# A change to a kernel

A Trainium2 kernel in raw Bass. Each change is traced through the code before it is run; then its result is given, and at the end why.

## The inputs

The reference program's inputs, by name, type and shape:

~~~text
r_feat_index: int32 [512, 39]
L0_rec_feat_value: float32 [512, 39]
L0_rec_emb_table: float32 [125000, 16]
L0_rec_linear_w: float32 [624, 1]
L0_rec_linear_b: float32 [1]
L0_rec_conv_w1: float32 [128, 39, 39]
L0_rec_conv_b1: float32 [128]
L0_rec_conv_w2: float32 [128, 64, 39]
L0_rec_conv_b2: float32 [128]
L0_rec_deep_w1: float32 [624, 400]
L0_rec_deep_b1: float32 [400]
L0_rec_bn_g1: float32 [400]
L0_rec_bn_b1: float32 [400]
L0_rec_deep_w2: float32 [400, 400]
L0_rec_deep_b2: float32 [400]
L0_rec_bn_g2: float32 [400]
L0_rec_bn_b2: float32 [400]
L0_rec_out_w: float32 [593, 1]
L0_rec_out_b: float32 [1]
~~~

## The kernel

This version passes the check below.

~~~python
import concourse.bass as bass
from concourse import mybir
from contextlib import ExitStack
BATCH, FIELDS, DIM, VOCAB = 512, 39, 16, 125000
H1, H2 = 128, 128
NEXT = H1 // 2
HIDDEN = 400
BN_EPS = 1e-5
ROWS = 64
BLOCKS = BATCH // ROWS
TOK = DIM * ROWS
BANK = 512
CHUNKS = TOK // BANK
HALF_F = (FIELDS + 1) // 2
FLAT_FIELDS = [7, 7, 6]
FLAT_ROWS = [DIM * n for n in FLAT_FIELDS]
FLAT_TILES = [(q, half, DIM * min(n, FIELDS - HALF_F * half - 7 * q))
              for half in range(2) for q, n in enumerate(FLAT_FIELDS)]
OFFSETS = [[3 * t + 1, 3 * t + 2, 3 * t + 3] for t in range(6)] + [[0, 19]]
L1_TILES = len(OFFSETS)
L2_PAIRS = FIELDS // 2
TAIL = L2_PAIRS
L2_TILES = L2_PAIRS + 1
HID_K = 100
HID_T = HIDDEN // HID_K
HIGH_AT = 64
STACK = HIGH_AT + FIELDS
STEADY_X = [0, 2, 7, 9, 12, 14, 17]
X_AT = {0: [4, 6, 8, 10, 15, 17, 19], 1: [0, 3, 9, 11, 13, 15, 17], BLOCKS - 2: [0, 2, 4, 6, 8, 10, 12], BLOCKS - 1: []}
P_AT = {0: [(21, 18), (24, TAIL)], BLOCKS - 3: [], BLOCKS - 2: [],
        BLOCKS - 1: [(1, TAIL), (3, 18), (5, 17), (7, 16), (9, 15), (11, 14), (13, 13), (15, 12)]}
STEADY_P = [(20, 18), (23, TAIL)]
T_AT = {0: 13, 1: 7}
STEADY_T = 5
DVE_LOW = {-1: [], 0: [24], BLOCKS - 3: [26], BLOCKS - 2: [26], BLOCKS - 1: [1]}
POOL_LOW = {-1: [], 0: [], BLOCKS - 3: [1, 3, 5, 8, 10, 12, 15, 17, 20, 22, 24],
            BLOCKS - 2: [1, 3, 5, 7, 9, 11, 13, 15, 17, 19, 21, 23, 25], BLOCKS - 1: [0, 2, 4, 6, 8, 10, 12, 14, 16]}
STEADY_DVE_LOW = [23]
STEADY_POOL_LOW = [1, 4, 6, 10, 13, 16, 19, 22]
def order_of(j):
    if j < 0:
        return [('x', 0, t) for t in range(L1_TILES)]
    xs, ps = X_AT.get(j, STEADY_X), dict(P_AT.get(j, STEADY_P))
    loaded = iter([t for t in range(L2_TILES) if t not in ps.values()])
    tiles = []
    for n in range((L1_TILES if j < BLOCKS - 1 else 0) + L2_TILES):
        if n in xs:
            tiles.append(('x', j + 1, xs.index(n)))
        elif n in ps:
            tiles.append(('p', j, ps[n]))
        else:
            tiles.append(('d', j, next(loaded)))
    return tiles
SEQ, AT, WHERE = [], {}, []
for _j in range(-1, BLOCKS):
    for _n, _tile in enumerate(order_of(_j)):
        AT[_j, _n] = len(SEQ)
        SEQ.append(_tile)
        WHERE.append((_j, _n))
INDEX = {tile: s for s, tile in enumerate(SEQ)}
LAST_X = [INDEX['x', j, L1_TILES - 1] for j in range(BLOCKS)]
FIRST_X = [INDEX['x', j, 0] for j in range(BLOCKS)]
L2_OF = [[s for s, tile in enumerate(SEQ) if tile[0] in 'pd' and tile[1] == j] for j in range(BLOCKS)]
RING, PLACED_RING, HIGH_RING, LOW_RING = 9, 3, 6, 5
DVE_SPLITS = [s for s, (j, n) in enumerate(WHERE) if n in DVE_LOW.get(j, STEADY_DVE_LOW)]
POOL_SPLITS = [s for s, (j, n) in enumerate(WHERE) if n in POOL_LOW.get(j, STEADY_POOL_LOW)]
SPLITS = sorted(DVE_SPLITS + POOL_SPLITS)
LOADED = [s for s, tile in enumerate(SEQ) if tile[0] == 'd']
PLACED = [s for s, tile in enumerate(SEQ) if tile[0] in 'xp']
COPIED = [s for s, tile in enumerate(SEQ) if tile[0] == 'p']
PUT2_FROM = 2 * min(t for kind, _, t in SEQ if kind == 'p')
assert all(s in DVE_SPLITS for s, tile in enumerate(SEQ) if tile[2] == TAIL)
assert not set(DVE_SPLITS) & set(POOL_SPLITS)
def rows_of(s):
    kind, _, t = SEQ[s]
    return FIELDS * len(OFFSETS[t]) if kind == 'x' else 128
def is_tail(s):
    return SEQ[s][0] != 'x' and SEQ[s][2] == TAIL
def build(nc, idx, emb, lin_w, lin_b, w1a, w1b, b1, w2, b2, dw1, db1, g1, be1, dw2, db2, g2, be2,
          ow_lin, ow_hi, ow_h2, ow_y, ob, out):
    F32, F32R, I32 = mybir.dt.float32, mybir.dt.float32r, mybir.dt.int32
    ALU, ACT, AX = mybir.AluOpType, mybir.ActivationFunctionType, mybir.AxisListType
    xs = nc.dram_tensor("xs_scratch", [BLOCKS * FIELDS, TOK], F32).ap()
    def xs_rows(row, n, row_stride):
        return bass.AP(xs.tensor, row * TOK, [[row_stride * TOK, n], [1, TOK]])
    ctx = ExitStack()
    with ctx:
        def sb(name, shape, dt=F32):
            return ctx.enter_context(nc.sbuf_tensor(name, shape, dt))
        def ps(name, shape, dt=F32):
            return ctx.enter_context(nc.psum_tensor(name, shape, dt))
        def sem(name):
            return ctx.enter_context(nc.semaphore(name))
        idx_raw = sb("idx_raw", [128, BLOCKS, HALF_F], I32)
        idx_wrap = sb("idx_wrap", [128, BLOCKS, HALF_F], F32)
        idx_all = sb("idx_all", [128, BLOCKS, HALF_F], I32)
        G = sb("G", [128, 2, HALF_F * DIM])
        ident = sb("ident", [128, 128])
        flatT = sb("flatT", [FLAT_ROWS[0], len(FLAT_FIELDS), 2, BATCH])
        xT = sb("xT", [FLAT_ROWS[0], len(FLAT_FIELDS), 2, ROWS])
        ring = sb("ring", [128, RING, TOK])
        placed = sb("placed", [128, PLACED_RING, TOK])
        zh = sb("zh", [128, HIGH_RING, TOK], F32R)
        zl = sb("zl", [128, LOW_RING, TOK], F32R)
        xa = sb("xa", [3 * FIELDS, 2, TOK])
        x2 = sb("x2", [STACK, TOK])
        stack = sb("stack", [STACK, 3, TOK], F32R)
        w1b_sb = ring[0:3 * FIELDS, 0, 0:L1_TILES * H1].rearrange("p (t o) -> p t o", t=L1_TILES)
        eye2 = sb("eye2", [STACK, 2 * FIELDS], F32R)
        put1 = sb("put1", [STACK, L1_TILES, 128], F32R)
        put2 = sb("put2", [STACK, 2 * L2_TILES - PUT2_FROM, NEXT], F32R)
        hi = sb("hi", [128, TOK])
        h2s = sb("h2s", [128, TOK])
        hi_sum = sb("hi_sum", [128, BATCH])
        h2_sum = sb("h2_sum", [128, BATCH])
        w2s = sb("w2s", [128, L2_TILES, H2])
        w1s = sb("w1s", [3 * FIELDS, L1_TILES, H1])
        w1h = sb("w1h", [3 * FIELDS, L1_TILES, H1], F32R)
        w1l = sb("w1l", [3 * FIELDS, L1_TILES, H1], F32R)
        w2h = sb("w2h", [128, L2_TILES, H2], F32R)
        w2l = sb("w2l", [128, L2_TILES, H2], F32R)
        b1_sb = sb("b1_sb", [H1, 1])
        b1_dup = sb("b1_dup", [128, 1])
        b2_sb = sb("b2_sb", [H2, 1])
        dw1_sb = sb("dw1_sb", [FLAT_ROWS[0], len(FLAT_TILES), HIDDEN + 1])
        vec = sb("vec", [HID_K, 6, HID_T])
        lb_sb = sb("lb_sb", [HID_K + 1, 1])
        def pre(t):
            return (x2[0:HID_K, :] if t < 2 else xa[0:HID_K, (BLOCKS - 2) % 2, :])[:, BATCH * (t % 2):BATCH * (t % 2 + 1)]
        flat_room = flatT[:, :, :, :].rearrange("p q h b -> p (q h b)")
        act = flat_room[0:HID_K + 1, 0:HID_T * BATCH].rearrange("p (t b) -> p t b", t=HID_T)
        dw2_rooms = [xa[0:HID_K, (BLOCKS - 1) % 2, 0:2 * HIDDEN].rearrange("p (t o) -> p t o", t=2),
                     flat_room[0:HID_K, HID_T * BATCH:HID_T * BATCH + 2 * HIDDEN].rearrange("p (t o) -> p t o", t=2)]
        stats = sb("stats", [HID_K, HID_T, 6])
        mv = sb("mv", [HID_K, HID_T, 2])
        bn = sb("bn", [HID_K, 8, HID_T])
        scale = sb("scale", [HID_K, 2, HID_T])
        shift = sb("shift", [HID_K, 2, HID_T])
        ow_hi_sb = sb("ow_hi_sb", [128, 1])
        ow_h2_sb = sb("ow_h2_sb", [H2, 1])
        ow_y_sb = sb("ow_y_sb", [HID_K + 1, HID_T])
        ob_sb = sb("ob_sb", [1, 1])
        res = sb("res", [1, BATCH])
        p_n = [ps("p_n0", [128, TOK]), ps("p_n1", [128, TOK])]
        p_h2 = ps("p_h2", [H2, TOK])
        p_x = ps("p_x", [128, TOK])
        s_idx = sem("s_idx")
        s_clamp = sem("s_clamp")
        s_w = sem("s_w")
        s_small = sem("s_small")
        s_ident = sem("s_ident")
        s_gather = [sem("s_gather0"), sem("s_gather1")]
        s_zero = sem("s_zero")
        s_sym = sem("s_sym")
        s_eye = sem("s_eye")
        s_put = sem("s_put")
        s_wh = sem("s_wh")
        s_wl = sem("s_wl")
        s_tp = sem("s_tp")
        s_x = sem("s_x")
        s_te = sem("s_te")
        s_xs = sem("s_xs")
        s_x2 = sem("s_x2")
        s_xa = sem("s_xa")
        s_high_x = sem("s_high_x")
        s_low_x = sem("s_low_x")
        s_load = [sem(f"s_load{r}") for r in range(RING)]
        s_place = sem("s_place")
        s_copy = sem("s_copy")
        s_z = sem("s_z")
        s_zh = sem("s_zh")
        s_low_dve = sem("s_low_dve")
        s_low_pool = sem("s_low_pool")
        s_mm = sem("s_mm")
        s_n = sem("s_n")
        s_hi = sem("s_hi")
        s_dup = sem("s_dup")
        s_hi_sum = sem("s_hi_sum")
        s_h2 = sem("s_h2")
        s_h2_sum = sem("s_h2_sum")
        s_deep = sem("s_deep")
        s_pre = sem("s_pre")
        s_bn = sem("s_bn")
        s_eps = sem("s_eps")
        s_root = sem("s_root")
        s_coef = sem("s_coef")
        s_act = sem("s_act")
        s_lin = sem("s_lin")
        s_dw2 = sem("s_dw2")
        s_acc = sem("s_acc")
        s_res = sem("s_res")
        s_out = sem("s_out")
        s_past = sem("s_past")
        def own_wait(eng, semaphore, value):
            eng.wait_ge(semaphore, value)
            eng.sem_inc(s_past, 1)
        def z_of(s):
            if SEQ[s][0] == 'd':
                return ring[0:rows_of(s), LOADED.index(s) % RING, :]
            return placed[0:rows_of(s), PLACED.index(s) % PLACED_RING, :]
        def high_of(s):
            return zh[0:rows_of(s), SPLITS.index(s) % HIGH_RING, :]
        def low_of(s):
            return zl[0:rows_of(s), SPLITS.index(s) % LOW_RING, :]
        def wait_low_room(eng, s):
            if SPLITS.index(s) >= LOW_RING:
                own_wait(eng, s_mm, SPLITS[SPLITS.index(s) - LOW_RING] + 1)
        def room_of_t(b):
            return p_n[1] if b == 1 else p_x
        def wait_used(eng, s):
            if s in DVE_SPLITS:
                own_wait(eng, s_low_dve, DVE_SPLITS.index(s) + 1)
            elif s in POOL_SPLITS:
                own_wait(eng, s_low_pool, POOL_SPLITS.index(s) + 1)
            else:
                own_wait(eng, s_mm, s + 1)
        block = ctx.enter_context(nc.Block())
        weight_parts = [(w1h[:, 0:6, :], w1l[:, 0:6, :], w1s[:, 0:6, :]),
                        (w1h[0:78, 6, :], w1l[0:78, 6, :], w1s[0:78, 6, :]),
                        (w2h[:, :, :], w2l[:, :, :], w2s[:, :, :])]
        XS_PARTS = [(0, None, 7), (1, None, 7), (2, 0, 6), (2, 1, 5)]
        XS_LANDED = 16 * len(XS_PARTS)
        XA_LANDED, X2_LANDED = 16 * 3, 16 * 2
        SMALL = 16 * (4 + 2 * len(FLAT_TILES) + 6 + 6)
        LOW_BEHIND, COPY_AHEAD = 2, 3
        S5, S6, S7 = BLOCKS - 3, BLOCKS - 2, BLOCKS - 1
        T_PE, T_ACT = {1: (-1, 3)}, {1: (-1, 3)}
        for b in range(2, BLOCKS):
            t_at = T_AT.get(b - 2, STEADY_T)
            T_PE[b], T_ACT[b] = (b - 2, t_at - 4), (b - 2, t_at)
        XA_ACT = {b: (at[0], at[1] + 5) for b, at in T_ACT.items()}
        HIGH_X_ACT = {b: (at[0], at[1] + 13) for b, at in T_ACT.items()}
        LOW_X_POOL = {b: (at[0], at[1] + 14) for b, at in T_ACT.items()}
        XA_ACT[1], HIGH_X_ACT[1] = (-1, 3), (-1, 6)
        LOW_X_DVE = (0, 0)
        HI_ACT, DUP_ACT, N_ACT = {}, {}, {}
        for b in range(1, BLOCKS):
            j, n = WHERE[LAST_X[b]]
            HI_ACT[b], DUP_ACT[b], N_ACT[b] = (j, n + 3), (j, n + 4), (j, n + 5)
        H2_ACT = {b: (b + 1, 2) for b in range(BLOCKS - 1)}
        HI_SUM = {b: (at[0], at[1] + 2) for b, at in N_ACT.items()}
        HI_SUM[0] = (0, 3)
        H2_SUM = {b: (b + 1, 5) for b in range(BLOCKS - 1)}
        DEEP1_AT = [(S5, 13), (S5, 17), (S6, 13), (S6, 17)]
        BIAS1_AT = [(S5, 20), (S5, 24), (S6, 20), (S6, 23)]
        STAT1_AT = [(S5, 22), (S5, 26), (S6, 22), (S6, 25)]
        EPS1_AT, ROOT1_AT, COEF1_AT, ACT1_AT = (S6, 25), (S6, 24), (S6, 26), (S6, 26)
        DEEP2_AT = [(S7, 1), (S7, 3), (S7, 5), (S7, 7)]
        BIAS2_AT = [(S7, 5), (S7, 7), (S7, 9), (S7, 11)]
        STAT2_AT = [(S7, 6), (S7, 8), (S7, 10), (S7, 12)]
        EPS2_AT, ROOT2_AT, COEF2_AT, ACT2_AT = (S7, 12), (S7, 12), (S7, 13), (S7, 14)
        DW2_AT = [(S6, 14), (S6, 23)]
        TOTAL_AT = (S7, 15)
        GATHERS = {}
        for b in range(3, BLOCKS):
            for f in range(HALF_F):
                GATHERS.setdefault((b - 3, 2 + 23 * f // HALF_F), []).append((b, f))
        def works_at(s, *works):
            return [work for (j, n), work in works if AT[j, 0] + n == s]
        def each(table, work):
            return [(at, lambda b=b: work(b)) for b, at in (table.items() if isinstance(table, dict) else enumerate(table))]
        def scratch_write(eng, b, parts):
            for q, half, fields in parts:
                halves = 2 if half is None else 1
                half = half or 0
                row = b * FIELDS + 7 * q + HALF_F * half
                dst = bass.AP(xs.tensor, row * TOK, [[ROWS, DIM * fields], [HALF_F * TOK, halves], [1, ROWS]])
                eng.dma_start(dst, xT[0:DIM * fields, q, half:half + halves, :]).then_inc(s_xs, 16)
        def load_x(eng, b):
            for at in (0, HIGH_AT):
                eng.dma_start(x2[at:at + FIELDS, :], xs_rows(b * FIELDS, FIELDS, 1)).then_inc(s_x2, 16)
            for g in range(3):
                eng.dma_start(xa[FIELDS * g:FIELDS * (g + 1), b % 2, :], xs_rows(b * FIELDS, FIELDS, 1)).then_inc(s_xa, 16)
        @block.sync
        def _(sp):
            sp.dma_start(idx_raw[:, :, :], idx).then_inc(s_idx, 16)
            sp.dma_start(w1s[:, 0:6, :], w1a[:, 0:6, :]).then_inc(s_w, 16)
            sp.dma_start(w1s[0:78, 6, :], w1a[0:78, 6, :]).then_inc(s_w, 16)
            sp.dma_start(w1b_sb[:, 0:6, :], w1b[:, 0:6, :]).then_inc(s_w, 16)
            sp.dma_start(w1b_sb[FIELDS:2 * FIELDS, 6, :], w1b[FIELDS:2 * FIELDS, 6, :]).then_inc(s_w, 16)
            sp.dma_start(w2s[:, 0:L2_PAIRS, :], w2[0:128 * L2_PAIRS, :].rearrange("(t p) o -> p t o", p=128)).then_inc(s_w, 16)
            for half in range(2):
                sp.dma_start(w2s[NEXT * half:NEXT * (half + 1), TAIL, :], w2[128 * L2_PAIRS:, :]).then_inc(s_w, 16)
            sp.dma_start(b1_sb[:, :], b1).then_inc(s_small, 16)
            for half in range(2):
                sp.dma_start(b1_dup[NEXT * half:NEXT * (half + 1), :], b1[0:NEXT, :]).then_inc(s_small, 16)
            sp.dma_start(b2_sb[:, :], b2).then_inc(s_small, 16)
            row = 0
            for n, (_, _, r) in enumerate(FLAT_TILES):
                sp.dma_start(dw1_sb[0:r, n, 0:HIDDEN], dw1[row:row + r, :]).then_inc(s_small, 16)
                sp.dma_start(dw1_sb[0:r, n, HIDDEN:], lin_w[row:row + r, :]).then_inc(s_small, 16)
                row += r
            for n, v in enumerate((db1, g1, be1, db2, g2, be2)):
                sp.dma_start(vec[:, n, :], v).then_inc(s_small, 16)
            sp.wait_ge(s_zero, 4)
            for dst, src in ((lb_sb[HID_K:, :], lin_b), (ow_y_sb[HID_K:, HID_T - 1:], ow_lin),
                             (ow_y_sb[0:HID_K, :], ow_y), (ow_h2_sb[:, :], ow_h2), (ob_sb[:, :], ob)):
                sp.dma_start(dst, src).then_inc(s_small, 16)
            sp.dma_start(ow_hi_sb[NEXT:128, :], ow_hi).then_inc(s_small, 16)
            own_wait(sp, s_x, len(FLAT_ROWS))
            scratch_write(sp, 0, XS_PARTS[2:])
            own_wait(sp, s_xs, XS_LANDED)
            load_x(sp, 0)
            for m, s in enumerate(LOADED):
                _, j, t = SEQ[s]
                if s == L2_OF[j][0] or LOADED[m - 1] < L2_OF[j][0]:
                    own_wait(sp, s_xs, XS_LANDED * (j + 1))
                if m == 0:
                    own_wait(sp, s_sym, 2)
                if m >= RING:
                    wait_used(sp, LOADED[m - RING])
                for half in range(2):
                    sp.dma_start(ring[NEXT * half:NEXT * (half + 1), m % RING, :],
                                 xs_rows(j * FIELDS + min(2 * t + half, FIELDS - 1), NEXT, 0)).then_inc(s_load[m % RING], 16)
            sp.wait_ge(s_res, 1)
            sp.dma_start(out.rearrange("b o -> o b"), res[:, :]).then_inc(s_out, 16)
            sp.wait_ge(s_out, 16)
        @block.gpsimd
        def _(pool):
            def gather(b, f):
                nc.gpsimd.indirect_dma_start(
                    G[:, b % 2, DIM * f:DIM * (f + 1)], None, emb[:, :],
                    bass.IndirectOffsetOnAxis(idx_all[:, b, f:f + 1], 0)).then_inc(s_gather[b % 2], 16)
            def low_x(b):
                own_wait(pool, s_high_x, b + 1)
                nc.gpsimd.tensor_tensor(stack[0:FIELDS, b % 3, :], x2[0:FIELDS, :], stack[0:FIELDS, b % 3, :].bitcast(F32),
                                        ALU.subtract).then_inc(s_low_x, 1)
            def low_part(s):
                wait_low_room(pool, s)
                own_wait(pool, s_zh, SPLITS.index(s) + 1)
                nc.gpsimd.tensor_tensor(low_of(s), z_of(s), high_of(s).bitcast(F32), ALU.subtract).then_inc(s_low_pool, 1)
            nc.gpsimd.memset(ident[:, :], 0.0).then_inc(s_ident, 1)
            pool.wait_ge(s_ident, 1)
            nc.gpsimd.affine_select(out=ident[:, :], in_=ident[:, :], compare_op=ALU.not_equal, fill=1.0,
                                    base=0, pattern=[[-1, 128]], channel_multiplier=1).then_inc(s_ident, 1)
            pool.wait_ge(s_clamp, 3)
            for b in range(2):
                for f in range(HALF_F):
                    gather(b, f)
            own_wait(pool, s_tp, 1)
            for f in range(HALF_F):
                gather(2, f)
            works = each({b: at for b, at in LOW_X_POOL.items() if b > 1}, low_x)
            for s, (j, n) in enumerate(WHERE):
                if s in POOL_SPLITS:
                    low_part(s)
                for b, f in GATHERS.get((j, n), []):
                    if f == 0:
                        own_wait(pool, s_tp, b - 1)
                    gather(b, f)
                for work in works_at(s, *works):
                    work()
        @block.vector
        def _(dve):
            dve.wait_ge(s_idx, 16)
            nc.vector.tensor_scalar(idx_wrap[:, :, :], idx_raw[:, :, :], 0.0, float(VOCAB), ALU.is_lt, ALU.mult).then_inc(s_clamp, 1)
            dve.wait_ge(s_clamp, 1)
            nc.vector.tensor_tensor(idx_wrap[:, :, :], idx_wrap[:, :, :], idx_raw[:, :, :], ALU.add).then_inc(s_clamp, 1)
            dve.wait_ge(s_clamp, 2)
            nc.vector.tensor_scalar(idx_all[:, :, :], idx_wrap[:, :, :], 0.0, float(VOCAB - 1), ALU.max, ALU.min).then_inc(s_clamp, 1)
            nc.vector.memset(w1b_sb[0:FIELDS, 6, :], 0.0).then_inc(s_zero, 1)
            nc.vector.memset(lb_sb[96:, :], 0.0).then_inc(s_zero, 1)
            nc.vector.memset(x2[:, :], 0.0).then_inc(s_zero, 1)
            nc.vector.memset(put1[:, :, :].bitcast(F32), 0.0).then_inc(s_zero, 1)
            dve.wait_ge(s_zero, 4)
            dve.wait_ge(s_ident, 2)
            for copy in range(2):
                nc.vector.tensor_copy(eye2[0:HIGH_AT, FIELDS * copy:FIELDS * (copy + 1)], ident[0:HIGH_AT, 0:FIELDS]).then_inc(s_eye, 1)
                nc.vector.tensor_copy(eye2[HIGH_AT:, FIELDS * copy:FIELDS * (copy + 1)], ident[HIGH_AT:STACK, HIGH_AT:STACK]).then_inc(s_eye, 1)
            dve.wait_ge(s_eye, 4)
            one = eye2[:, :].bitcast(F32)
            for t, offs in enumerate(OFFSETS):
                for g, off in enumerate(offs):
                    nc.vector.tensor_copy(put1[:, t, FIELDS * g:FIELDS * (g + 1)], one[:, off:off + FIELDS]).then_inc(s_put, 1)
            for f in range(PUT2_FROM, 2 * L2_TILES):
                nc.vector.tensor_copy(put2[:, f - PUT2_FROM, :], one[:, min(f, FIELDS - 1):min(f, FIELDS - 1) + 1].to_broadcast([STACK, NEXT])).then_inc(s_put, 1)
            dve.wait_ge(s_w, 7 * 16)
            nc.vector.tensor_tensor(w1s[:, 0:6, :], w1s[:, 0:6, :], w1b_sb[:, 0:6, :], ALU.add).then_inc(s_sym, 1)
            nc.vector.tensor_tensor(w1s[0:78, 6, :], w1s[0:78, 6, :], w1b_sb[0:78, 6, :], ALU.add).then_inc(s_sym, 1)
            dve.wait_ge(s_wh, 1)
            dve.wait_ge(s_sym, 2)
            for high, low, whole in weight_parts:
                last = nc.vector.tensor_tensor(low, whole, high.bitcast(F32), ALU.subtract)
            last.then_inc(s_wl, 1)
            def low_part(s):
                if is_tail(s):
                    dve.wait_ge(s_zh, SPLITS.index(s) + 1)
                    nc.vector.tensor_tensor(high_of(s)[NEXT:128, :], z_of(s)[NEXT:128, :], high_of(s)[NEXT:128, :].bitcast(F32),
                                            ALU.subtract).then_inc(s_low_dve, 1)
                else:
                    wait_low_room(dve, s)
                    dve.wait_ge(s_zh, SPLITS.index(s) + 1)
                    nc.vector.tensor_tensor(low_of(s), z_of(s), high_of(s).bitcast(F32), ALU.subtract).then_inc(s_low_dve, 1)
            def low_x(b):
                dve.wait_ge(s_high_x, b + 1)
                nc.vector.tensor_tensor(stack[0:FIELDS, b, :], x2[0:FIELDS, :], stack[0:FIELDS, b, :].bitcast(F32),
                                        ALU.subtract).then_inc(s_low_x, 1)
            def product(s):
                kind, b, t = SEQ[s]
                r = rows_of(s)
                if kind == 'd':
                    m = LOADED.index(s)
                    dve.wait_ge(s_load[m % RING], 32 * (m // RING + 1))
                    x = z_of(s)
                elif kind == 'p':
                    dve.wait_ge(s_copy, COPIED.index(s) + 1)
                    x = z_of(s)
                else:
                    a = PLACED.index(s)
                    if a >= PLACED_RING:
                        wait_used(dve, PLACED[a - PLACED_RING])
                    dve.wait_ge(s_place, a + 1)
                    x = (p_h2 if s < L1_TILES and a % 2 else p_x)[0:r, :]
                if kind == 'x':
                    dve.wait_ge(s_xa, XA_LANDED * (b + 1))
                    by = xa[0:r, b % 2, :]
                else:
                    dve.wait_ge(s_n, b + 1)
                    by = p_n[b % 2][:, :]
                nc.vector.tensor_tensor(z_of(s), by, x, ALU.mult).then_inc(s_z, 1)
            def sum_d(dst, src, b):
                return nc.vector.tensor_reduce(dst[:, ROWS * b:ROWS * (b + 1)],
                                               src.rearrange("p (d b) -> p b d", d=DIM), AX.X, ALU.add)
            def sum_h2(b):
                dve.wait_ge(s_h2, b + 1)
                sum_d(h2_sum[:, :], h2s[:, :], b).then_inc(s_h2_sum, 1)
            def sum_hi(b):
                dve.wait_ge(s_hi, b + 1)
                sum_d(hi_sum[NEXT:128, :], hi[NEXT:128, :], b).then_inc(s_hi_sum, 1)
            count = [0]
            def chain(ins):
                count[0] += 1
                ins.then_inc(s_bn, 1)
                dve.wait_ge(s_bn, count[0])
            def statistics(layer, t):
                dve.wait_ge(s_pre, layer * HID_T + t + 1)
                chain(nc.vector.bn_stats(stats[:, t, :], pre(t)))
                chain(nc.vector.bn_aggr(mv[:, t, :], stats[:, t, :]))
            def add_eps(layer):
                nc.vector.tensor_scalar(bn[:, 0, :], mv[:, :, 1], BN_EPS, None, ALU.add).then_inc(s_eps, 1)
            def coefficients(layer):
                dve.wait_ge(s_root, layer + 1)
                chain(nc.vector.reciprocal(bn[:, 2, :], bn[:, 1, :]))
                chain(nc.vector.tensor_tensor(bn[:, 3, :], bn[:, 0, :], bn[:, 2, :], ALU.mult))
                chain(nc.vector.tensor_tensor(bn[:, 4, :], bn[:, 3, :], bn[:, 1, :], ALU.add))
                chain(nc.vector.tensor_scalar(bn[:, 5, :], bn[:, 4, :], 0.5, None, ALU.mult))
                chain(nc.vector.reciprocal(bn[:, 6, :], bn[:, 5, :]))
                chain(nc.vector.tensor_tensor(scale[:, layer, :], bn[:, 6, :], vec[:, 3 * layer + 1, :], ALU.mult))
                chain(nc.vector.tensor_tensor(bn[:, 7, :], mv[:, :, 0], scale[:, layer, :], ALU.mult))
                nc.vector.tensor_tensor(shift[:, layer, :], vec[:, 3 * layer + 2, :], bn[:, 7, :], ALU.subtract).then_inc(s_coef, 1)
            works = [(LOW_X_DVE, lambda: low_x(1))] + each(HI_SUM, sum_hi) + each(H2_SUM, sum_h2)
            works += each(STAT1_AT, lambda t: statistics(0, t)) + each(STAT2_AT, lambda t: statistics(1, t))
            works += [(EPS1_AT, lambda: add_eps(0)), (COEF1_AT, lambda: (dve.wait_ge(s_small, SMALL), coefficients(0)))]
            works += [(EPS2_AT, lambda: add_eps(1)), (COEF2_AT, lambda: coefficients(1))]
            low_x(0)
            for s in range(len(SEQ)):
                product(s)
                if s - LOW_BEHIND in DVE_SPLITS:
                    low_part(s - LOW_BEHIND)
                for work in works_at(s, *works):
                    work()
            for s in range(len(SEQ) - LOW_BEHIND, len(SEQ)):
                if s in DVE_SPLITS:
                    low_part(s)
            sum_h2(BLOCKS - 1)
        @block.tensor
        def _(pe):
            def transposes(b):
                own_wait(pe, s_gather[b % 2], 16 * HALF_F * (b // 2 + 1))
                if b >= 2:
                    room_in_p_x(('t', b))
                for q, r in enumerate(FLAT_ROWS):
                    last = nc.tensor.transpose(room_of_t(b)[0:r, 128 * q:128 * (q + 1)],
                                               G[:, b % 2, FLAT_ROWS[0] * q:FLAT_ROWS[0] * q + r], ident[:, :])
                last.then_inc(s_tp, 1)
            user = [('t', 0)]
            def room_in_p_x(by):
                what, n = user[0]
                if what == 't':
                    pe.wait_ge(s_te, n + 1)
                elif what == 'tile' and n in COPIED:
                    pe.wait_ge(s_copy, COPIED.index(n) + 1)
                elif what == 'tile':
                    pe.wait_ge(s_z, n + 1)
                else:
                    pe.wait_ge(s_pre, n + 1)
                    if n == HID_T - 1:
                        pe.wait_ge(s_lin, 1)
                user[0] = by
            def place(s):
                kind, b, t = SEQ[s]
                a = PLACED.index(s)
                if kind == 'x' and t == 0:
                    pe.wait_ge(s_low_x, b + 1)
                acc = p_x
                if s < L1_TILES and a % 2:
                    acc = p_h2
                    if a >= 2:
                        pe.wait_ge(s_z, s - 1)
                elif s < L1_TILES and a:
                    pe.wait_ge(s_z, s - 1)
                    user[0] = ('tile', s)
                else:
                    room_in_p_x(('tile', s))
                put = put1[:, t, :] if kind == 'x' else put2[:, 2 * t - PUT2_FROM:2 * t - PUT2_FROM + 2, :].rearrange("p f c -> p (f c)")
                for c in range(CHUNKS):
                    last = nc.tensor.matmul(acc[:, BANK * c:BANK * (c + 1)], put, stack[:, b % 3, BANK * c:BANK * (c + 1)],
                                            start=True, stop=True)
                last.then_inc(s_place, 1)
            def contract(s):
                kind, b, t = SEQ[s]
                layer = 1 if kind == 'x' else 2
                r = rows_of(s)
                if layer == 1:
                    acc, first, final = p_n[b % 2], s == FIRST_X[b], s == LAST_X[b]
                    if first and b == 1:
                        pe.wait_ge(s_te, 2)
                    if first and b >= 2:
                        pe.wait_ge(s_z, L2_OF[b - 2][-1] + 1)
                else:
                    acc, first, final = p_h2, s == L2_OF[b][0], s == L2_OF[b][-1]
                    if first and b:
                        pe.wait_ge(s_h2, b)
                def mm(c, w, x, start=False, stop=False):
                    return nc.tensor.matmul(acc[:, BANK * c:BANK * (c + 1)], w, x[:, BANK * c:BANK * (c + 1)],
                                            start=start, stop=stop)
                if s not in SPLITS:
                    pe.wait_ge(s_z, s + 1)
                    w = (w1s if layer == 1 else w2s)[0:r, t, :]
                    for c in range(CHUNKS):
                        last = mm(c, w, z_of(s), first, final)
                else:
                    wh, wl = ((w1h, w1l) if layer == 1 else (w2h, w2l))
                    wh, wl = wh[0:r, t, :], wl[0:r, t, :]
                    high, low = high_of(s), low_of(s)
                    rest, count = (s_low_dve, DVE_SPLITS) if s in DVE_SPLITS else (s_low_pool, POOL_SPLITS)
                    if is_tail(s):
                        pe.wait_ge(rest, count.index(s) + 1)
                        for c in range(CHUNKS):
                            mm(c, wl, high, first)
                        for c in range(CHUNKS):
                            last = mm(c, wh, high, False, final)
                    else:
                        pe.wait_ge(s_zh, SPLITS.index(s) + 1)
                        for c in range(CHUNKS):
                            mm(c, wl, high, first)
                        for c in range(CHUNKS):
                            mm(c, wh, high)
                        pe.wait_ge(rest, count.index(s) + 1)
                        for c in range(CHUNKS):
                            last = mm(c, wh, low, False, final)
                last.then_inc(s_mm, 1)
            def deep(layer, t):
                n = layer * HID_T + t
                p_d = (p_x if layer == 0 else p_n[0])[:, BANK * (t % 2):BANK * (t % 2 + 1)]
                if n == 0:
                    pe.wait_ge(s_te, BLOCKS)
                    pe.wait_ge(s_small, SMALL)
                if layer == 0:
                    room_in_p_x(('deep', n))
                else:
                    pe.wait_ge(s_act, HID_T)
                    pe.wait_ge(s_lin, 1)
                    if t == 0:
                        pe.wait_ge(s_dw2, 32)
                        pe.wait_ge(s_z, L2_OF[BLOCKS - 2][-1] + 1)
                    if t >= 2:
                        pe.wait_ge(s_pre, n - 1)
                if layer == 0:
                    parts = [(dw1_sb[0:r, c, :], flatT[0:r, q, half, :]) for c, (q, half, r) in enumerate(FLAT_TILES)]
                else:
                    parts = [(dw2_rooms[c // 2][:, c % 2, :], act[0:HID_K, c, :]) for c in range(HID_T)]
                end = HIDDEN + 1 if n == HID_T - 1 else HID_K * (t + 1)
                for c, (w, x) in enumerate(parts):
                    last = nc.tensor.matmul(p_d[0:end - HID_K * t, :], w[:, HID_K * t:end], x,
                                            start=c == 0, stop=c == len(parts) - 1)
                last.then_inc(s_deep, 1)
            total = p_n[0][0:1, 0:BANK]
            def total_begin():
                pe.wait_ge(s_hi_sum, BLOCKS)
                pe.wait_ge(s_pre, 2 * HID_T)
                nc.tensor.matmul(total, ow_hi_sb[NEXT:128, :], hi_sum[NEXT:128, :], start=True, stop=False)
                pe.wait_ge(s_act, 2 * HID_T)
                for t in range(HID_T):
                    r = HID_K if t < HID_T - 1 else HID_K + 1
                    nc.tensor.matmul(total, ow_y_sb[0:r, t:t + 1], act[0:r, t, :], start=False, stop=False)
            pe.wait_ge(s_ident, 2)
            transposes(0)
            pe.wait_ge(s_put, sum(map(len, OFFSETS)) + 2 * L2_TILES - PUT2_FROM)
            for s in range(3):
                place(s)
            pe.wait_ge(s_wl, 1)
            place_after = {}
            free_at, transposed = 0, set()
            for s in PLACED[3:]:
                for b, (j, n) in T_PE.items():
                    if b > 1 and b not in transposed and AT[T_ACT[b]] < s:
                        transposed.add(b)
                        free_at = max(free_at, AT[j, 0] + n + 2)
                at = s - 3 if s < L1_TILES or s == FIRST_X[1] else max(free_at, s - 6, L1_TILES - 1)
                assert at <= s - 3
                place_after.setdefault(at, []).append(s)
                free_at = max(at, s - 5 if s in COPIED else s - 2)
            works = each(T_PE, transposes)
            works += each(DEEP1_AT, lambda t: deep(0, t)) + each(DEEP2_AT, lambda t: deep(1, t))
            works += [(TOTAL_AT, total_begin)]
            for s in range(len(SEQ)):
                contract(s)
                for work in works_at(s, *works):
                    work()
                for a in sorted(place_after.get(s, [])):
                    place(a)
            pe.wait_ge(s_h2_sum, BLOCKS)
            nc.tensor.matmul(total, ow_h2_sb[:, :], h2_sum[:, :], start=False, stop=True).then_inc(s_acc, 1)
        @block.scalar
        def _(sc):
            sc.wait_ge(s_sym, 2)
            for high, _, whole in weight_parts:
                last = nc.scalar.activation(high, whole, ACT.Copy)
            last.then_inc(s_wh, 1)
            def out_of_transposes(b):
                sc.wait_ge(s_tp, b + 1)
                for q, r in enumerate(FLAT_ROWS):
                    nc.scalar.activation(xT[0:r, q, :, :].rearrange("p a b -> p (a b)"), room_of_t(b)[0:r, 128 * q:128 * (q + 1)],
                                         ACT.Copy).then_inc(s_x, 1)
                for q, r in enumerate(FLAT_ROWS):
                    last = nc.scalar.activation(flatT[0:r, q, :, ROWS * b:ROWS * (b + 1)],
                                                room_of_t(b)[0:r, 128 * q:128 * (q + 1)].rearrange("p (a b) -> p a b", a=2), ACT.Copy)
                last.then_inc(s_te, 1)
                own_wait(sc, s_x, len(FLAT_ROWS) * (b + 1))
                scratch_write(nc.scalar, b, XS_PARTS if b else XS_PARTS[:2])
            def load_fields(b):
                own_wait(sc, s_xs, XS_LANDED * (b + 1))
                own_wait(sc, s_low_x, b)
                if b >= 2:
                    own_wait(sc, s_z, LAST_X[b - 2] + 1)
                load_x(nc.scalar, b)
            def load_dw2(part):
                if part == 0:
                    own_wait(sc, s_z, LAST_X[BLOCKS - 1] + 1)
                else:
                    own_wait(sc, s_deep, HID_T)
                nc.scalar.dma_start(dw2_rooms[part], dw2[2 * HID_K * part:2 * HID_K * (part + 1), :].rearrange(
                    "(t p) o -> p t o", p=HID_K)).then_inc(s_dw2, 16)
            def high_x(b):
                sc.wait_ge(s_x2, X2_LANDED * (b + 1))
                if b >= 3:
                    placed_by = [a for a, s in enumerate(PLACED) if SEQ[s][1] == b - 3][-1]
                    sc.wait_ge(s_place, placed_by + 1)
                nc.scalar.activation(stack[:, b % 3, :], x2[:, :], ACT.Copy).then_inc(s_high_x, 1)
            def high_part(s):
                q = SPLITS.index(s)
                sc.wait_ge(s_z, s + 1)
                if q >= HIGH_RING:
                    sc.wait_ge(s_mm, SPLITS[q - HIGH_RING] + 1)
                nc.scalar.activation(high_of(s), z_of(s), ACT.Copy).then_inc(s_zh, 1)
            def hi_out_of_l1(b):
                sc.wait_ge(s_mm, LAST_X[b] + 1)
                if b:
                    sc.wait_ge(s_hi_sum, b)
                nc.scalar.activation(hi[NEXT:128, :], p_n[b % 2][NEXT:128, :], ACT.Relu, bias=b1_sb[NEXT:128, :]).then_inc(s_hi, 1)
            def copy_fields(s):
                a = PLACED.index(s)
                if a >= PLACED_RING:
                    wait_used(sc, PLACED[a - PLACED_RING])
                sc.wait_ge(s_place, a + 1)
                nc.scalar.activation(z_of(s), p_x[:, :], ACT.Copy).then_inc(s_copy, 1)
            def second_n(b):
                sc.wait_ge(s_hi, b + 1)
                nc.scalar.activation(p_n[b % 2][NEXT:128, :], p_n[b % 2][0:NEXT, :], ACT.Relu,
                                     bias=b1_dup[NEXT:128, :]).then_inc(s_dup, 1)
            def first_n(b):
                sc.wait_ge(s_dup, b + 1)
                nc.scalar.activation(p_n[b % 2][0:NEXT, :], p_n[b % 2][0:NEXT, :], ACT.Relu,
                                     bias=b1_dup[0:NEXT, :]).then_inc(s_n, 1)
            def out_of_l2(b):
                sc.wait_ge(s_mm, L2_OF[b][-1] + 1)
                if b:
                    sc.wait_ge(s_h2_sum, b)
                nc.scalar.activation(h2s[:, :], p_h2[:, :], ACT.Relu, bias=b2_sb[:, :]).then_inc(s_h2, 1)
            def deep_bias(layer, t):
                n = layer * HID_T + t
                p_d = (p_x if layer == 0 else p_n[0])[:, BANK * (t % 2):BANK * (t % 2 + 1)]
                sc.wait_ge(s_deep, n + 1)
                if layer:
                    sc.wait_ge(s_act, HID_T)
                elif t < 2:
                    sc.wait_ge(s_low_x, BLOCKS)
                else:
                    sc.wait_ge(s_z, LAST_X[BLOCKS - 2] + 1)
                nc.scalar.activation(pre(t), p_d[0:HID_K, :], ACT.Identity, bias=vec[:, 3 * layer, t:t + 1]).then_inc(s_pre, 1)
                if n == HID_T - 1:
                    nc.scalar.activation(act[96:HID_K + 1, t, :], p_d[96:HID_K + 1, :], ACT.Identity,
                                         bias=lb_sb[96:, :]).then_inc(s_lin, 1)
            def deep_root(layer):
                sc.wait_ge(s_eps, layer + 1)
                nc.scalar.activation(bn[:, 1, :], bn[:, 0, :], ACT.Sqrt).then_inc(s_root, 1)
            def deep_act(layer):
                sc.wait_ge(s_coef, layer + 1)
                if layer:
                    sc.wait_ge(s_deep, 2 * HID_T)
                else:
                    sc.wait_ge(s_lin, 1)
                for t in range(HID_T):
                    nc.scalar.activation(act[0:HID_K, t, :], pre(t), ACT.Relu, bias=shift[:, layer, t:t + 1],
                                         scale=scale[:, layer, t:t + 1]).then_inc(s_act, 1)
            out_of_transposes(0)
            high_x(0)
            works = [((-1, 6), lambda: (sc.wait_ge(s_small, SMALL), hi_out_of_l1(0), second_n(0), first_n(0)))]
            works += each(T_ACT, out_of_transposes) + each(XA_ACT, load_fields) + each(HIGH_X_ACT, high_x)
            works += each(HI_ACT, hi_out_of_l1) + each(DUP_ACT, second_n) + each(N_ACT, first_n) + each(H2_ACT, out_of_l2)
            works += each(BIAS1_AT, lambda t: deep_bias(0, t)) + each(BIAS2_AT, lambda t: deep_bias(1, t))
            works += each(DW2_AT, load_dw2) + [(ROOT1_AT, lambda: deep_root(0)), (ACT1_AT, lambda: deep_act(0))]
            works += [(ROOT2_AT, lambda: deep_root(1)), (ACT2_AT, lambda: deep_act(1))]
            for s in range(len(SEQ)):
                if s in SPLITS:
                    high_part(s)
                for work in works_at(s, *works):
                    work()
                if s + COPY_AHEAD in COPIED:
                    copy_fields(s + COPY_AHEAD)
            out_of_l2(BLOCKS - 1)
            sc.wait_ge(s_acc, 1)
            nc.scalar.activation(res[:, :], p_n[0][0:1, 0:BANK], ACT.Identity, bias=ob_sb[:, :]).then_inc(s_res, 1)
def kernel(**inputs):
    import numpy as _np
    import concourse.bacc as _bacc
    from concourse import mybir as _mybir
    from concourse.bass_utils import run_bass_kernel_spmd as _run
    a = {k.replace("L0_rec_", ""): _np.asarray(v) for k, v in inputs.items()}
    w1 = a["conv_w1"]
    i = _np.arange(FIELDS)
    order = [k for tile in OFFSETS for k in tile]
    fwd = _np.concatenate([w1[:, i, (i + k) % FIELDS].T for k in order] + [w1[:, i, i].T])
    bwd = _np.concatenate([w1[:, (i + k) % FIELDS, i].T for k in order] + [w1[:, i, i].T])
    fields = _np.minimum(_np.arange(2 * HALF_F), FIELDS - 1).reshape(2, HALF_F)
    idx = a["r_feat_index"].reshape(BLOCKS, ROWS, FIELDS)[:, :, fields].transpose(2, 1, 0, 3).reshape(128, BLOCKS, HALF_F)
    def tiles(w):
        return w.reshape(L1_TILES, 3 * FIELDS, H1).transpose(1, 0, 2)
    def hidden(v):
        return v.reshape(HID_T, HID_K).T
    ow = a["out_w"]
    cuts = [0, 1, 1 + NEXT, 1 + NEXT + H2, 1 + NEXT + H2 + HIDDEN]
    ow_lin, ow_hi, ow_h2, ow_y = (ow[cuts[n]:cuts[n + 1]] for n in range(4))
    sent = {
        "idx": idx, "emb": a["emb_table"],
        "lin_w": a["linear_w"], "lin_b": a["linear_b"].reshape(1, 1),
        "w1a": tiles(fwd), "w1b": tiles(bwd), "b1": a["conv_b1"].reshape(H1, 1),
        "w2": a["conv_w2"].transpose(2, 1, 0).reshape(FIELDS * NEXT, H2), "b2": a["conv_b2"].reshape(H2, 1),
        "dw1": a["deep_w1"], "db1": hidden(a["deep_b1"]), "g1": hidden(a["bn_g1"]), "be1": hidden(a["bn_b1"]),
        "dw2": a["deep_w2"], "db2": hidden(a["deep_b2"]), "g2": hidden(a["bn_g2"]), "be2": hidden(a["bn_b2"]),
        "ow_lin": ow_lin, "ow_hi": ow_hi, "ow_h2": ow_h2, "ow_y": hidden(ow_y), "ob": a["out_b"].reshape(1, 1),
    }
    nc = _bacc.Bacc("TRN2", target_bir_lowering=False, num_devices=1)
    arrays, args = {}, []
    for name, v in sent.items():
        v = _np.ascontiguousarray(v)
        arrays[f"in_{name}"] = v
        args.append(nc.dram_tensor(f"in_{name}", v.shape, _mybir.dt.from_np(v.dtype), kind="ExternalInput").ap())
    out = nc.dram_tensor("out_y", (BATCH, 1), _mybir.dt.float32, kind="ExternalOutput").ap()
    build(nc, *args, out)
    r = _run(nc, [arrays], core_ids=[0])
    return r.results[0]["out_y"]
~~~

## The check

Each version is built for the chip and then run in the instruction-level simulator with its race detector on. The run must end, and the outputs must be finite and agree with the reference within bounds. A version can fail by a data race, a semaphore race, a deadlock, NaN or inf, wrong values, a read of memory that it has not written, or a refusal by the build. The simulator fills memory that was never written with NaN and refuses most reads of bytes that still belong to an earlier tile.

## Change 1, to the kernel above

~~~diff
--- before.py
+++ after.py
@@ -26,22 +26,21 @@
 HIGH_AT = 64
 STACK = HIGH_AT + FIELDS
 STEADY_X = [0, 2, 7, 9, 12, 14, 17]
-X_AT = {0: [4, 6, 8, 10, 15, 17, 19], 1: [0, 3, 9, 11, 13, 15, 17], BLOCKS - 2: [0, 2, 4, 6, 8, 10, 12], BLOCKS - 1: []}
-P_AT = {0: [(21, 18), (24, TAIL)], BLOCKS - 3: [], BLOCKS - 2: [],
-        BLOCKS - 1: [(1, TAIL), (3, 18), (5, 17), (7, 16), (9, 15), (11, 14), (13, 13), (15, 12)]}
+X_AT = {0: [4, 6, 8, 10, 15, 17, 19], 1: [4, 6, 9, 11, 13, 15, 17], BLOCKS - 2: [2, 4, 6, 8, 10, 12, 14], BLOCKS - 1: []}
+P_AT = {0: [(21, 18), (24, TAIL)], BLOCKS - 3: [], BLOCKS - 2: [], BLOCKS - 1: []}
 STEADY_P = [(20, 18), (23, TAIL)]
-T_AT = {0: 13, 1: 7}
-STEADY_T = 5
-DVE_LOW = {-1: [], 0: [24], BLOCKS - 3: [26], BLOCKS - 2: [26], BLOCKS - 1: [1]}
-POOL_LOW = {-1: [], 0: [], BLOCKS - 3: [1, 3, 5, 8, 10, 12, 15, 17, 20, 22, 24],
-            BLOCKS - 2: [1, 3, 5, 7, 9, 11, 13, 15, 17, 19, 21, 23, 25], BLOCKS - 1: [0, 2, 4, 6, 8, 10, 12, 14, 16]}
-STEADY_DVE_LOW = [23]
+T_AT = {0: 13}
+STEADY_T = 7
+DVE_LOW = {-1: [], 0: [2, 9, 13, 18, 24, 26], BLOCKS - 3: [1, 6, 11, 16], BLOCKS - 2: [0, 5, 16, 20], BLOCKS - 1: [0, 4, 8, 12, 16]}
+POOL_LOW = {-1: [], 0: [], BLOCKS - 3: [3, 5, 8, 10, 13, 15, 18, 20, 22, 24],
+            BLOCKS - 2: [1, 3, 7, 9, 11, 13, 15, 17, 19, 21, 23, 25], BLOCKS - 1: [1, 3, 5, 7, 9, 11, 13, 15]}
+STEADY_DVE_LOW = [3, 8, 15, 23, 25]
 STEADY_POOL_LOW = [1, 4, 6, 10, 13, 16, 19, 22]
 def order_of(j):
     if j < 0:
         return [('x', 0, t) for t in range(L1_TILES)]
     xs, ps = X_AT.get(j, STEADY_X), dict(P_AT.get(j, STEADY_P))
-    loaded = iter([t for t in range(L2_TILES) if t not in ps.values()])
+    loaded = iter([t for t in [TAIL, *range(L2_PAIRS)] if t not in ps.values()])
     tiles = []
     for n in range((L1_TILES if j < BLOCKS - 1 else 0) + L2_TILES):
         if n in xs:
@@ -61,13 +60,13 @@
 LAST_X = [INDEX['x', j, L1_TILES - 1] for j in range(BLOCKS)]
 FIRST_X = [INDEX['x', j, 0] for j in range(BLOCKS)]
 L2_OF = [[s for s, tile in enumerate(SEQ) if tile[0] in 'pd' and tile[1] == j] for j in range(BLOCKS)]
-RING, PLACED_RING, HIGH_RING, LOW_RING = 9, 3, 6, 5
+RING, PLACED_RING, HIGH_RING, LOW_RING = 9, 5, 5, 4
 DVE_SPLITS = [s for s, (j, n) in enumerate(WHERE) if n in DVE_LOW.get(j, STEADY_DVE_LOW)]
 POOL_SPLITS = [s for s, (j, n) in enumerate(WHERE) if n in POOL_LOW.get(j, STEADY_POOL_LOW)]
 SPLITS = sorted(DVE_SPLITS + POOL_SPLITS)
 LOADED = [s for s, tile in enumerate(SEQ) if tile[0] == 'd']
 PLACED = [s for s, tile in enumerate(SEQ) if tile[0] in 'xp']
-COPIED = [s for s, tile in enumerate(SEQ) if tile[0] == 'p']
+COPIED = [s for s in PLACED if s >= L1_TILES]
 PUT2_FROM = 2 * min(t for kind, _, t in SEQ if kind == 'p')
 assert all(s in DVE_SPLITS for s, tile in enumerate(SEQ) if tile[2] == TAIL)
 assert not set(DVE_SPLITS) & set(POOL_SPLITS)
@@ -222,16 +221,16 @@
         XS_LANDED = 16 * len(XS_PARTS)
         XA_LANDED, X2_LANDED = 16 * 3, 16 * 2
         SMALL = 16 * (4 + 2 * len(FLAT_TILES) + 6 + 6)
-        LOW_BEHIND, COPY_AHEAD = 2, 3
+        LOW_BEHIND, COPY_AHEAD, PLACE_AHEAD = 4, 2, 7
         S5, S6, S7 = BLOCKS - 3, BLOCKS - 2, BLOCKS - 1
-        T_PE, T_ACT = {1: (-1, 3)}, {1: (-1, 3)}
+        T_PE, T_ACT = {1: (-1, 5)}, {1: (-1, 5)}
         for b in range(2, BLOCKS):
             t_at = T_AT.get(b - 2, STEADY_T)
-            T_PE[b], T_ACT[b] = (b - 2, t_at - 4), (b - 2, t_at)
+            T_PE[b], T_ACT[b] = (b - 2, t_at - 5), (b - 2, t_at)
         XA_ACT = {b: (at[0], at[1] + 5) for b, at in T_ACT.items()}
-        HIGH_X_ACT = {b: (at[0], at[1] + 13) for b, at in T_ACT.items()}
-        LOW_X_POOL = {b: (at[0], at[1] + 14) for b, at in T_ACT.items()}
-        XA_ACT[1], HIGH_X_ACT[1] = (-1, 3), (-1, 6)
+        HIGH_X_ACT = {b: (at[0], at[1] + 12) for b, at in T_ACT.items()}
+        LOW_X_POOL = {b: (at[0], at[1] + 13) for b, at in T_ACT.items()}
+        XA_ACT[1], HIGH_X_ACT[1] = (-1, 5), (-1, 6)
         LOW_X_DVE = (0, 0)
         HI_ACT, DUP_ACT, N_ACT = {}, {}, {}
         for b in range(1, BLOCKS):
@@ -241,9 +240,9 @@
         HI_SUM = {b: (at[0], at[1] + 2) for b, at in N_ACT.items()}
         HI_SUM[0] = (0, 3)
         H2_SUM = {b: (b + 1, 5) for b in range(BLOCKS - 1)}
-        DEEP1_AT = [(S5, 13), (S5, 17), (S6, 13), (S6, 17)]
-        BIAS1_AT = [(S5, 20), (S5, 24), (S6, 20), (S6, 23)]
-        STAT1_AT = [(S5, 22), (S5, 26), (S6, 22), (S6, 25)]
+        DEEP1_AT = [(S5, 12), (S5, 15), (S6, 13), (S6, 16)]
+        BIAS1_AT = [(S5, 20), (S5, 23), (S6, 21), (S6, 24)]
+        STAT1_AT = [(S5, 22), (S5, 25), (S6, 23), (S6, 25)]
         EPS1_AT, ROOT1_AT, COEF1_AT, ACT1_AT = (S6, 25), (S6, 24), (S6, 26), (S6, 26)
         DEEP2_AT = [(S7, 1), (S7, 3), (S7, 5), (S7, 7)]
         BIAS2_AT = [(S7, 5), (S7, 7), (S7, 9), (S7, 11)]
@@ -402,7 +401,7 @@
                     m = LOADED.index(s)
                     dve.wait_ge(s_load[m % RING], 32 * (m // RING + 1))
                     x = z_of(s)
-                elif kind == 'p':
+                elif s in COPIED:
                     dve.wait_ge(s_copy, COPIED.index(s) + 1)
                     x = z_of(s)
                 else:
@@ -410,7 +409,7 @@
                     if a >= PLACED_RING:
                         wait_used(dve, PLACED[a - PLACED_RING])
                     dve.wait_ge(s_place, a + 1)
-                    x = (p_h2 if s < L1_TILES and a % 2 else p_x)[0:r, :]
+                    x = (p_h2 if a % 2 else p_x)[0:r, :]
                 if kind == 'x':
                     dve.wait_ge(s_xa, XA_LANDED * (b + 1))
                     by = xa[0:r, b % 2, :]
@@ -556,8 +555,10 @@
                 if n == 0:
                     pe.wait_ge(s_te, BLOCKS)
                     pe.wait_ge(s_small, SMALL)
-                if layer == 0:
+                if layer == 0 and t % 2 == 0:
                     room_in_p_x(('deep', n))
+                elif layer == 0:
+                    user[0] = ('deep', n)
                 else:
                     pe.wait_ge(s_act, HID_T)
                     pe.wait_ge(s_lin, 1)
@@ -590,17 +591,10 @@
             for s in range(3):
                 place(s)
             pe.wait_ge(s_wl, 1)
-            place_after = {}
-            free_at, transposed = 0, set()
+            place_after, after = {}, 0
             for s in PLACED[3:]:
-                for b, (j, n) in T_PE.items():
-                    if b > 1 and b not in transposed and AT[T_ACT[b]] < s:
-                        transposed.add(b)
-                        free_at = max(free_at, AT[j, 0] + n + 2)
-                at = s - 3 if s < L1_TILES or s == FIRST_X[1] else max(free_at, s - 6, L1_TILES - 1)
-                assert at <= s - 3
-                place_after.setdefault(at, []).append(s)
-                free_at = max(at, s - 5 if s in COPIED else s - 2)
+                after = max(after, s - (3 if s < L1_TILES or s == FIRST_X[1] else PLACE_AHEAD))
+                place_after.setdefault(after, []).append(s)
             works = each(T_PE, transposes)
             works += each(DEEP1_AT, lambda t: deep(0, t)) + each(DEEP2_AT, lambda t: deep(1, t))
             works += [(TOTAL_AT, total_begin)]
@@ -664,7 +658,7 @@
                 if a >= PLACED_RING:
                     wait_used(sc, PLACED[a - PLACED_RING])
                 sc.wait_ge(s_place, a + 1)
-                nc.scalar.activation(z_of(s), p_x[:, :], ACT.Copy).then_inc(s_copy, 1)
+                nc.scalar.activation(z_of(s), p_x[0:rows_of(s), :], ACT.Copy).then_inc(s_copy, 1)
             def second_n(b):
                 sc.wait_ge(s_hi, b + 1)
                 nc.scalar.activation(p_n[b % 2][NEXT:128, :], p_n[b % 2][0:NEXT, :], ACT.Relu,
~~~

### Trace

1. Hunks in order.
- Tables: `X_AT`, `P_AT`, `DVE_LOW`, `POOL_LOW`, `STEADY_DVE_LOW` alter tile order and splits, `T_AT` and `STEADY_T` the transpose positions; the tail becomes the first loaded tile.
- Rings: `PLACED_RING` 3 to 5, `HIGH_RING` 6 to 5, `LOW_RING` 5 to 4. `COPIED` now holds every placed tile with s >= 7.
- `LOW_BEHIND` 4, `COPY_AHEAD` 2, new `PLACE_AHEAD` 7; transpose, `high_x`, `low_x` and first deep layer positions move.
- `product`: every copied tile reads `z_of(s)` after `s_copy`.
- `deep`: odd t in layer 0 no longer waits for `p_x`.
- `place_after` is simplified, and its assert goes.
- `copy_fields` reads `p_x[0:rows_of(s), :]`.

2. Asserts and space. With BLOCKS = 8, TAIL sits at n=24 in block 0 (DVE list has 24), n=23 in blocks 1 to 4 (list has 23), n=1 in block 5 (x takes n=0), and n=0 in blocks 6 and 7. All are in the DVE lists. No number is shared by a DVE and Pool list. Ring growth is +2 -1 -1 = 0 tiles. `PUT2_FROM` becomes 36, so `put2` shrinks from 16 slots to 4; t=18 uses slots 0:2 and t=19 uses 2:4. The `s_put` total follows the same formula. The build has what it needs.

3. Is a loaded first tail contracted correctly? Both halves load row `min(2 * t + half, 38)` = 38. PE waits `rest`, then `mm(c, wl, high, first)` starts the group and the last L2 tile carries `final`. High and low halves share one `zh` slot, as before. Values agree.

4. Prologue. For s=0..6 a equals s, so `(p_h2 if a % 2 else p_x)` matches `place`. Product 5 writes slot 0 after `wait_used(PLACED[0])`, that is `s_mm` 1. The first copied tile is s=11 (a=7, slot 2), waiting `s_mm` 3. The copy covers rows_of(s) rows, the matmul writes all 128, and the product reads the same rows. In-place multiplication waits for its `s_copy` count, and ACT copies in ascending order. Closed.

5. Does `p_x` get overwritten early? For s >= 7 `room_in_p_x` waits `s_copy` of the preceding tile; the first, s=11, finds ('tile', 6), which is not copied, and waits `s_z` 7. Transposes go through the same call. Both PSUM banks are therefore released before the next writer.

6. Block 0 on PE. Tiles 11, 13, 15 are all placed after contract 8. Placing 15 needs copy 13, at ACT iteration 11, which needs only product 9 for its split. Contract 9 needs DVE `low_part(9)` after product 13, which needs copy 13. No edge returns to contract 9, so it moves.

7. Transpose 2 runs after contract 15 and waits copy 17, at ACT iteration 15. Placing 22 then waits `s_te` 3, at ACT iteration 20. That needs products 16 and 20; product 20 needs load m=9, freed by `s_mm` 8. Contract 16 is not required. `low_x(2)` runs on Pool at (0,26) after ACT's (0,25); PE waits for it after (0,24) to place (1,4). ACT's earlier `hi_out_of_l1(1)` needs contract (0,19) and `s_hi_sum` 1, from DVE at (0,3). The loop suspected here does not close.

8. Block 1: transpose 3 at PE (1,2) waits copy (1,6) at ACT (1,4), past `out_of_l2(0)`, which needs contract (0,26). That contract needs low (0,26) after product (1,3), whose ring slot belongs to (0,18), freed by the low at product (0,22). Contract (1,0) waits `s_h2` 1 from ACT (1,2); only high (1,1) precedes, needing contract (0,9).

9. Steady block. Transpose at PE 2 waits copy 7 at ACT 5; placing 9 then waits ACT 7, whose highs 3, 4, 6 need contracts from the preceding block. DVE low 8 follows product 12, needing copy 12 at ACT 10 and place 12 after PE 5. Low 23 follows the next block's product 0, whose place comes after contract 20 and waits `low_x` on Pool at 20 (ACT 19). Low 25 follows next product 2, placed after contract 22 and copied at ACT (next, 0). Each prerequisite lies before the contract that waits.

10. Are the shorter rings a deadlock or a hazard? Five splits back is at least 6 tiles: (6,21) waits contract (6,15), (7,9) waits (7,3). Contract (6,15) needs a Pool low, and DVE lows up to 14 are issued by product 18. Low slots wait for `SPLITS[i-4]` in `s_mm`. Placed slots wait five uses back, e.g. (5,17) waits (5,2). Slot reuse is ordered after the last reader.

11. Is the missing wait for odd deep t safe? deep 0 at (5,12) waits copy (5,17), at ACT 15, which releases both banks. No place lies between PE 12 and 15: tile 17 went in after 10, and (6,2) comes after 22. deep 1 writes the other bank. Placing (6,2) waits `s_pre` 2; ACT's biases come at 20 and 23. deep 2 waits copy (6,14), and deep 3 follows with no place between. The tile writer is also PE, whose matmuls complete in program order by the Trainium skill's TensorE page.

12. ACT at (5,20) waits `s_low_x` 8 from Pool (5,20). Pool's low 20 needs high 20, issued before the work, and contract 13. `load_dw2(0)` at ACT (6,14) waits product (6,14), whose copy came at ACT 12. ACT root at (6,24) follows bias 3; DVE statistics and eps at 25 then need only load slot 16, whose low was done at 20. Closed.

13. Last block. Contract (7,0) needs DVE low after product 4; DVE's first blocking statistic is at 6. Deep 1..3 follow contracts 3, 5, 7, and low 4 precedes the statistic at 8, low 8 the one at 12. ACT's high 11 needs contract 4. Low 16 falls in the final `range(len(SEQ) - LOW_BEHIND, ...)`, with len-4 = index 16. No split is missed.

14. Other buffers. `high_x(b)` at (b-2,19) waits the last place of block b-3; `load_fields` still waits `s_low_x`, `s_z` and `s_xs`, so `x2`, `xa`, `xT` keep their orders. Gathers still wait `s_tp`.

15. Weighing. No fault was followed to an end. The riskiest new access is the unguarded odd deep write to `p_x`, closed by `room_in_p_x(('deep', n))` at the preceding even t. A residual deadlock in the long dependence chains is the main doubt; the forecast is a pass.

Verdict before the run: it passes the check (chance of passing: 87 in 100).

### Result

The version passed the check.

## Why change 1 passed

A near version deadlocked:

~~~text
DeadlockException: Deadlock detected!
simulate(): machine quiescent with 42 timeline(s) still parked — deadlock:
  core 0 I-1424: parked on SemWait { wait: SyncWait { sync_type: semaphore, id: 133, ant_name: Some("s_zh"), wait_mode: sem_ge_imm, wait_value: Some(71), wait_reg: None }, receive_overhead_ns: 8 }
  core 0 I-2208: parked on SemWait { wait: SyncWait { sync_type: semaphore, id: 144, ant_name: Some("s_pre"), wait_mode: sem_ge_imm, wait_value: Some(1), wait_reg: None }, receive_overhead_ns: 7 }
[cut]
~~~

From that version to this one:

~~~diff
--- before.py
+++ after.py
@@ -556,6 +556,8 @@
                     pe.wait_ge(s_te, BLOCKS)
                     pe.wait_ge(s_small, SMALL)
-                if layer == 0:
+                if layer == 0 and t % 2 == 0:
                     room_in_p_x(('deep', n))
+                elif layer == 0:
+                    user[0] = ('deep', n)
                 else:
                     pe.wait_ge(s_act, HID_T)
~~~

The easiest place to break is the first deep layer's use of `p_x`. `DEEP1_AT` puts deep 0 after contract (5,12) and deep 1 after (5,15). In the near version deep 1 also called `room_in_p_x`; with `('deep', 0)` as user, that waits `s_pre` 1, the value in the message.

Only ACT's bias at (5,20) raises it. In the same ACT slot `HI_ACT` is listed first: `LAST_X[6]` is (5,17), so `hi_out_of_l1(6)` waits for contract (5,17), which PE has not reached. That is a cycle. `s_zh` 71 is the high part of (5,22), so that parked instruction is likely the Pool low part behind the same stall. The message names neither engine, and DVE's `statistics(0, 0)` at (5,22) waits for `s_pre` 1 too, so the parked `s_pre` line may be PE's deep 1 or that DVE wait behind the same stall.

Here odd t takes `user[0] = ('deep', n)` and does not wait. It is safe by the code: deep 0 has already waited for the copy of (5,17), which frees both banks; deep 1 writes the other bank, `BANK * (t % 2)`; and no place falls between contracts 12 and 15. The next place, (6,2) after contract (5,22), waits `s_pre` 2, after both biases have read. Deep 2 and deep 3 repeat this after the copy of (6,14).

The trace in hindsight. The forecast was right. Step 11 decided it: deep 0's wait covers both banks, deep 1 takes the other bank, and (6,2) waits `s_pre` 2. Recounted and holding: 4 `put2` slots, load m=9 freed by `s_mm` 8, (6,21) waiting for contract (6,15), (5,17) waiting for (5,2), and low 16 in the final loop.

Step 12 lists what ACT needs at (5,20) but omits `hi_out_of_l1(6)` and its contract (5,17), the edge that closed the near version's cycle. Here PE reaches (5,17) without waiting for the bias, so the omission does no damage. The pass settles, for the simulator, step 15's doubt about the long dependence chains; a chip run is not run.

To carry over. When two matmul groups fill different banks of one PSUM tensor and a wait between them is added or dropped, check that the first group's wait already freed both banks, and list every earlier wait in the consumer engine's slot that would raise the semaphore.
